# A change to a kernel

A Trainium2 kernel in Tile for eight cores. Each change is traced through the code before it is run; then its result is given, and at the end why.

## The inputs

From the reference program:

~~~python
kernel_name = 'mk_seq_postln_d1_jaxref_r4_9c2f24'
_drawn_inputs = setup_float32
def setup_float32(seed: int=0):
    np.random.seed(seed)
    _w = jnp.asarray
    def _L0_attn_setup():
        import jax, jax.numpy as jnp
        import numpy as np
        D_MODEL = 256
        NUM_HEADS = 16
        BATCH = 2
        SEQ = 512
        def _trunc_normal(key, shape, std):
            return jax.random.truncated_normal(key, -3.0, 3.0, shape, dtype=jnp.float32) * std
        key = jax.random.key(0)
        kx, kq, kk, kv, ko = jax.random.split(key, 5)
        std = (2.0 / (D_MODEL + D_MODEL)) ** 0.5
        return {'X': jax.random.normal(kx, (BATCH, SEQ, D_MODEL), dtype=jnp.float32), 'q_proj': _trunc_normal(kq, (D_MODEL, D_MODEL), std), 'k_proj': _trunc_normal(kk, (D_MODEL, D_MODEL), std), 'v_proj': _trunc_normal(kv, (D_MODEL, D_MODEL), std), 'o_proj': _trunc_normal(ko, (D_MODEL, D_MODEL), std)}
    _L0_attn_in = _L0_attn_setup()
    def _L0_ffn_setup():
        import jax, jax.numpy as jnp
        import numpy as np
        NUM_HEADS = 16
        TOP_K = 2
        key = jax.random.key(0)
        ks = jax.random.split(key, 5)
        B, S, D, E = (4, 512, 256, 8)
        scale = 0.02
        return {'x': jax.random.normal(ks[0], (B, S, D), dtype=jnp.float32), 'W_qkv': jax.random.normal(ks[1], (D, 3 * D), dtype=jnp.float32) * scale, 'b_qkv': jnp.zeros((3 * D,), dtype=jnp.float32), 'W_gate': jax.random.normal(ks[2], (D, E), dtype=jnp.float32) * scale, 'b_gate': jnp.zeros((E,), dtype=jnp.float32), 'W_experts': jax.random.normal(ks[3], (E, D, D), dtype=jnp.float32) * scale, 'b_experts': jnp.zeros((E, D), dtype=jnp.float32)}
    _L0_ffn_in = _L0_ffn_setup()
    _d = {'L0_attn_X': _L0_attn_in['X'], 'L0_attn_q_proj': _L0_attn_in['q_proj'], 'L0_attn_k_proj': _L0_attn_in['k_proj'], 'L0_attn_v_proj': _L0_attn_in['v_proj'], 'L0_attn_o_proj': _L0_attn_in['o_proj'], 'L0_ffn_W_qkv': _L0_ffn_in['W_qkv'], 'L0_ffn_b_qkv': _L0_ffn_in['b_qkv'], 'L0_ffn_W_gate': _L0_ffn_in['W_gate'], 'L0_ffn_b_gate': _L0_ffn_in['b_gate'], 'L0_ffn_W_experts': _L0_ffn_in['W_experts'], 'L0_ffn_b_experts': _L0_ffn_in['b_experts']}
    _x0 = _d['L0_attn_X']
    _d['L0_attn_X'] = jax.random.normal(jax.random.fold_in(jax.random.key(0), 1), (4, 2048, 256), dtype=_x0.dtype)
    del _x0
    return _d
def setup_float32(seed=0):
    import zlib
    import numpy as np
    out = dict(_drawn_inputs(seed))
    spreads = {'L0_ffn_b_qkv': (0.0, 0.1), 'L0_ffn_b_gate': (0.0, 0.1), 'L0_ffn_b_experts': (0.0, 0.33)}
    factors = {'L0_ffn_W_qkv': 4.558}
    for name, (base, spread) in spreads.items():
        noise = np.random.default_rng([zlib.crc32(name.encode()), seed]).standard_normal(out[name].shape)
        drawn = base * np.exp(spread * noise) if base else spread * noise
        out[name] = jnp.asarray(drawn.astype(out[name].dtype))
    for name, factor in factors.items():
        out[name] = (out[name] * factor).astype(out[name].dtype)
    return out
def setup_inputs():
    return {k: jnp.asarray(v).astype(jnp.bfloat16) for k, v in setup_float32(0).items()}
~~~

## The kernel

This version passes the check below. Parts that the changes do not touch are left out, as marked.

~~~python
import numpy as np
import concourse.bass as bass
from concourse import mybir
from concourse.kernels.custom_comms.subchip_allgather import tile_subchip_allgather
BF = mybir.dt.bfloat16
F32 = mybir.dt.float32
U32 = mybir.dt.uint32
AF = mybir.ActivationFunctionType
ALU = mybir.AluOpType
AX = mybir.AxisListType
PSUM = bass.MemoryType.PSUM
NPBF = mybir.dt.np(BF)
BIG = 30000.0
EPS = 1e-5
SCALE = 0.25
ONES2 = 0x3F803F80
LAG = 2
SLOT = 1815
def input_shard_spec():
    return {"L0_attn_X": (("core_a", "core_b"), None, None)}
class Lane:
    def __init__(self):
        self.q = []
    def add(self, cols, dve, name, fn, due=1e6):
        self.q.append((cols, dve, name, fn, due))
    def due(self):
        return min(x[4] - 0.75 * i for i, x in enumerate(self.q))
class Stream:
    def __init__(self, nc, ps, pp, lanes, done):
        self.nc, self.ps, self.pp, self.lanes, self.done = nc, ps, pp, lanes, done
        self.slot, self.pend, self.free, self.credit = 0, [], 0.0, 0.0
    def step(self, lane, at):
        cols, dve, name, fn, _ = lane.q.pop(0)
        fn()
        self.done.add(name)
        pe = cols * 0.833 + (107 if cols else 0)
        self.credit -= pe
        self.free = max(self.free, at) + pe + dve + 250
    def need(self, name):
        if name is None or name in self.done:
            return
        lane = next(l for l in self.lanes if any(x[2] == name for x in l.q))
        while name not in self.done:
            self.step(lane, self.slot * SLOT)
    def bg(self, off):
        at = self.slot * SLOT + off
        if self.free > at + 150 or self.credit < 250:
            return
        ready = [lane for lane in self.lanes if lane.q]
        if ready:
            self.step(min(ready, key=Lane.due), at)
    def run(self, u):
        if self.slot % 10 == 0: print("SLOT", self.slot, [len(l.q) for l in self.lanes])
        nc = self.nc
        for n in u["need"]:
            self.need(n)
        s = [self.ps.tile([128, 1024], F32, name="s", tag="s") for _ in range(2)]
        p = self.pp.tile([128, 2048], BF, name="p", tag="p")
        u["qk"](s)
        w = u["width"]
        for i in range(2):
            if w == 512:
                nc.scalar.activation(p[:, i * 1024:(i + 1) * 1024], s[i][:], AF.Exp, scale=SCALE)
            else:
                nc.scalar.activation(p[:, i * 1024:(i + 1) * 1024].rearrange("p (b c) -> p b c", b=2)[:, :, 0:w],
                                     s[i][:].rearrange("p (b c) -> p b c", b=2)[:, :, 0:w], AF.Exp, scale=SCALE)
        u["mask"](p)
        self.credit = min(max(self.credit, -300) + 740, 900)
        self.free = min(self.free, self.slot * SLOT + 600)
        self.pend.append((self.slot, u, p))
        self.bg(540)
        self.pv(self.slot - LAG)
        self.bg(1610)
        self.slot += 1
    def pv(self, upto, force=False):
        closed = False
        while self.pend and self.pend[0][0] <= upto:
            _, u, p = self.pend[0]
            if u["first"] and closed and not force:
                break
            self.pend.pop(0)
            for n in u["vneed"]:
                self.need(n)
            u["pv"](p)
            if u["done"]:
                u["done"]()
                closed = True
    def finish(self):
        print("LEFT", [(len(l.q), l.q[:1]) for l in self.lanes])
        for l in self.lanes:
            while l.q:
                self.step(l, self.slot * SLOT)
        while self.pend:
            self.pv(self.slot, True)
def kernel(tc, ins, outs):
    nc = tc.nc
    X = ins["L0_attn_X"]
# ... lines 98 to 114 left out
    c_qaug = nc.inline_tensor(qaug_d.astype(NPBF), name="c_qaug")
    c_aug = nc.inline_tensor(np.concatenate([ak, kind[:, 0:512]], 1).astype(NPBF), name="c_aug")
    c_qind = nc.inline_tensor(qind.astype(NPBF), name="c_qind")
    c_iota = nc.inline_tensor(np.tile(np.arange(8.0), (128, 1)).astype(np.float32), name="c_iota")
    ag_in = [nc.dram_tensor(f"ag_in{i}", [128, 4096], BF) for i in range(2)]
    ag_out = [nc.dram_tensor(f"ag_out{i}", [2, 128, 4096], BF) for i in range(2)]
    urgent, prep, own, fill = Lane(), Lane(), Lane(), Lane()
    done = set()
    with (
        tc.tile_pool(name="c", bufs=1) as cp,
        tc.tile_pool(name="p", bufs=LAG + 2) as pp,
        tc.tile_pool(name="w", bufs=2) as wp,
        tc.tile_pool(name="s", bufs=3, space=PSUM) as ps,
        tc.tile_pool(name="a", bufs=1, space=PSUM) as pa,
        tc.tile_pool(name="m", bufs=1, space=PSUM) as pm,
        tc.manual_schedule(),
    ):
        stream = Stream(nc, ps, pp, [urgent, prep, own, fill], done)
        def const(shape, dt, name, tag=None):
            return cp.tile(shape, dt, name=name, tag=tag or name)
        def bank(dt=F32, n=512, name="m"):
            return pm.tile([128, n], dt, name=name, tag="m")
        idb = const([128, 128], BF, "idb")
        xs = [const([128, 8, 256], BF, f"xs{t}") for t in range(2)]
# ... lines 139 to 142 left out
        wo = const([128, 2, 256], BF, "wo")
        def wload(eng, t, name):
            eng.dma_start(out=t[:], in_=ins[name].rearrange("(r p) d -> p r d", p=128))
        nc.sync.dma_start(out=idb[:], in_=c_id[:])
        wload(nc.scalar, wk, "L0_attn_k_proj")
        wload(nc.scalar, wq, "L0_attn_q_proj")
        pid = nc.sync.partition_id()
        half = nc.sync.snap(pid % 2)
        who = [half, 1 - half]
        def xload(t, j0):
            nc.sync.dma_start(
                out=xs[t][:, j0:j0 + 4, :],
                in_=xv[bass.ds(who[t], 1), :, j0:j0 + 4, :].rearrange("o p j d -> p (o j) d"))
# ... lines 156 to 178 left out
        iota8 = const([128, 8], F32, "iota8")
# ... lines 180 to 190 left out
        V1 = const([128, 2, 8, 16, 32], BF, "V1")
# ... lines 192 to 195 left out
        def u32(ap):
            return ap.bitcast(U32)
# ... lines 198 to 209 left out
        dummy = wp.tile([128, 8], F32, name="dummy", tag="dummy")
        nc.scalar.activation(dummy[:], warm[:, 0:8], AF.Exp)
        wps = ps.tile([128, 1024], F32, name="wps", tag="s")
        for i in range(5):
            nc.tensor.matmul(wps[:, 0:512], lhsT=warm[:, 0:128], rhs=warm[:], start=True, stop=True)
        def copy(eng, o, i):
            if eng == "v":
                nc.vector.tensor_copy(o, i)
            else:
                nc.scalar.copy(o, i)
        def wtrans(src, dst, padded, eng, s):
            for r in range(2):
                for kt in range(2):
                    nc.tensor.transpose(s[:, (kt * 2 + r) * 128:(kt * 2 + r + 1) * 128],
                                        src[:, r, kt * 128:(kt + 1) * 128], idb[:])
            if padded:
                copy(eng, dst[:].rearrange("p k h c -> p (k h) c")[:, :, 0:16],
                     s[:].rearrange("p (m c) -> p m c", c=16))
            else:
                copy(eng, dst[:].rearrange("p k c -> p (k c)"), s[:])
        wvT = const([128, 2, 256], BF, "wvT")
        woT = const([128, 2, 256], BF, "woT")
        xT = const([128, 2, 2, 1024], BF, "xT")
        KT1 = const([128, 4, 2, 1024], BF, "KT1")
        QT1 = const([128, 4, 1024], BF, "QT1")
        def start_bank(i, dt=F32):
            if i % 2:
                return bank(dt)
            return pa.tile([128, 512], dt, name="sb", tag="acc")
        def xtrans(j0, t, kt, eng, s):
            for j in range(4):
                nc.tensor.transpose(s[:, j * 128:(j + 1) * 128], xs[t][:, j0 + j, kt * 128:(kt + 1) * 128], idb[:])
            copy(eng, xT[:, kt, t, j0 * 128:(j0 + 4) * 128], s[:])
        def proj_k(h2, g, t, eng, m):
            c = slice(h2 * 512, h2 * 512 + 512)
            for kt in range(2):
                nc.tensor.matmul(m[:], lhsT=wkT[:, kt, 4 * g:4 * g + 4, :], rhs=xT[:, kt, t, c],
                                 start=(kt == 0), stop=(kt == 1 and t == 0))
            if t == 1:
                nc.tensor.matmul(m[:], lhsT=ak_s, rhs=kind_s[:, c], start=False, stop=True)
            copy(eng, KT1[:, g, t, c], m[:])
        def proj_q(h2, g, eng, m):
            c = slice(h2 * 512, h2 * 512 + 512)
            for kt in range(2):
                nc.tensor.matmul(m[:], lhsT=wqT[:, kt, 4 * g:4 * g + 4, :], rhs=xT[:, kt, 0, c],
                                 start=(kt == 0), stop=False)
            nc.tensor.matmul(m[:], lhsT=ak_s, rhs=qind_s[:, c], start=False, stop=True)
            copy(eng, QT1[:, g, c], m[:])
        def sbank(dt=F32):
            return ps.tile([128, 512], dt, name="sbk", tag="s")
        def proj_k_half(qt, g, t):
            c = slice(qt * 256, qt * 256 + 256)
            m = bank()
            for kt in range(2):
                nc.tensor.matmul(m[:, 0:256], lhsT=wkT[:, kt, 4 * g:4 * g + 4, :], rhs=xT[:, kt, t, c],
                                 start=(kt == 0), stop=(kt == 1))
            if t == 1:
                nc.vector.tensor_tensor(KT1[:, g, t, c], m[:, 0:256], kaug[:, c], ALU.add)
            else:
                nc.vector.tensor_copy(KT1[:, g, t, c], m[:, 0:256])
        def proj_q_half(qt, g):
            c = slice(qt * 256, qt * 256 + 256)
            m = bank()
            for kt in range(2):
                nc.tensor.matmul(m[:, 0:256], lhsT=wqT[:, kt, 4 * g:4 * g + 4, :], rhs=xT[:, kt, 0, c],
                                 start=(kt == 0), stop=(kt == 1))
            nc.vector.tensor_tensor(QT1[:, g, c], m[:, 0:256], qaug[:, c], ALU.add)
        def proj_v_half(t, j):
            m = bank()
            for kt in range(2):
                nc.tensor.matmul(m[:, 0:256], lhsT=xT[:, kt, t, j * 128:(j + 1) * 128], rhs=wvT[:, kt, :],
                                 start=(kt == 0), stop=(kt == 1))
            nc.vector.tensor_copy(V1[:, t, j, :, 0:16], m[:, 0:256].rearrange("p (m c) -> p m c", c=16))
# ... lines 283 to 290 left out
        proj_k(0, 0, 1, "v", start_bank(0))
        wtrans(wv, wvT, False, "a", start_bank(1, BF))
        def b2col():
            m = bank()
            for i in range(2):
                for g in range(4):
                    nc.tensor.matmul(m[:, i * 4 + g:i * 4 + g + 1], lhsT=b2r[:, i, 4 * g:4 * g + 4, :],
                                     rhs=ones_r[:, 0:1], start=True, stop=True)
            nc.vector.tensor_copy(b2c[:], m[:, 0:8])
        def vbias():
            m = bank()
            nc.tensor.matmul(m[:, 0:256], lhsT=ones_r[:], rhs=bqkv_r[:, 512:768], start=True, stop=True)
            nc.tensor.matmul(m[:, 256:264], lhsT=ones_r[:], rhs=bg_r[:], start=True, stop=True)
            nc.vector.tensor_copy(vb[:], m[:, 0:264])
        b2c = const([128, 8], F32, "b2c")
        vb = const([128, 264], F32, "vb")
        def wprep():
            for i in range(2):
                dst = (wq2, wk2)[i]
                for kt in range(2):
                    nc.gpsimd.tensor_copy(dst[:, kt, :, 0:16],
                                          wqkv[:, kt, i * 256:i * 256 + 256].rearrange("p (h c) -> p h c", c=16))
                nc.gpsimd.tensor_copy(b2r[:, i, :, 0:16],
                                      bqkv_r[:, i * 256:i * 256 + 256].rearrange("p (h c) -> p h c", c=16))
        def prep_v(j):
            for t in range(2):
                prep.add(512, 340, f"v{t}{j}", lambda t=t: proj_v_half(t, j), 2 + t + j if j < 4 else 28 + j - 4)
        def prep_k(qt, g):
            for t in range(2):
                prep.add(512, 340, f"k{qt}{g}{t}", lambda t=t: proj_k_half(qt, g, t),
                         5 * g if qt < 2 else 28 + 13 * g)
        def prep_q(qt, g):
            prep.add(512, 340, f"q{qt}{g}", lambda: proj_q_half(qt, g), 5 * g if qt < 2 else 20 + 13 * g)
        for j in range(4):
            prep_v(j)
        for g in range(1, 4):
            for qt in range(2):
                prep_q(qt, g)
            for qt in range(2):
                prep_k(qt, g)
        prep.add(512, 350, "woT", lambda: wtrans(wo, woT, False, "v", bank(BF)), 24)
        for t in range(2):
            for kt in range(2):
                prep.add(512, 350, f"xt{t}{kt}", lambda t=t, kt=kt: xtrans(4, t, kt, "v", bank(BF)), 20 + 4 * t)
        for g in range(4):
            for qt in (2, 3):
                prep_q(qt, g)
            for qt in (2, 3):
                prep_k(qt, g)
                if g == 0:
                    prep_v(2 * qt)
                    prep_v(2 * qt + 1)
        prep.add(0, 0, "wprep", wprep)
        prep.add(100, 200, "b2c", b2col)
        prep.add(400, 350, "vb", vbias)
        def l1_phase(T, fin):
            banks = []
            for j in range(4 * T):
                banks.append([(0, j, 0)])
                banks.append([(1, j, 0)])
            b = 4 * T
            banks += [[(0, b, 0)], [(1, b, 0)],
                      [(0, b + 1, 1), (0, b + 3, 3)], [(1, b + 1, 1), (1, b + 3, 3)],
                      [(0, b + 2, 2), (1, b + 2, 2)]]
            for g in range(4):
                acc = {}
                for bi, bk in enumerate(banks):
                    stream.run(l1_pass(T, g, bk, bi == 0, bi == len(banks) - 1, acc, fin))
        def l1_pass(T, g, bk, first, last, acc, fin):
            need = [] if (T == 0 and g == 0) else [f"q{2 * T + i}{g}" for i in range(2)]
            vneed = []
            for t, j, s in bk:
                if (j // 4, g) != (0, 0):
                    need.append(f"k{j // 2}{g}{t}")
                vneed.append(f"v{t}{j}")
            pieces, c = [], 0
            for (t, j, s) in bk:
                pieces.append((t, j, s, c, 512 - 128 * s))
                c += 512 - 128 * s
            row = lambda h: slice(32 * h, 32 * h + 32)
            def qk(sc):
                for t, j, s, c, n in pieces:
                    for h in range(4):
                        c0 = (h % 2) * 512 + c
                        nc.tensor.matmul(sc[h // 2][:, c0:c0 + n], lhsT=KT1[row(h), g, t, j * 128:(j + 1) * 128],
                                         rhs=QT1[row(h), g, T * 512 + 128 * s:T * 512 + 512], start=True, stop=True)
            def mask(p):
                for t, j, s, c, n in pieces:
                    if t == 0 and j >= 4 * T:
                        for i in range(2):
                            v = p[:, 1024 * i:1024 * i + 1024].rearrange("p (b c) -> p b c", b=2)[:, :, c:c + 128]
                            nc.gpsimd.affine_select(out=v, in_=v, pattern=[[0, 2], [1, 128]], compare_op=ALU.is_ge,
                                                    fill=0.0, base=0, channel_multiplier=-1)
            def pv(p):
                if first:
                    acc["t"] = pa.tile([128, 512], F32, name="acc", tag="acc")
                for i, (t, j, s, c, n) in enumerate(pieces):
                    for h in range(4):
                        nc.tensor.matmul(acc["t"][row(h), 128 * s:512], lhsT=V1[:, t, j, 4 * g + h, :],
                                         rhs=p[:, h * 512 + c:h * 512 + c + n], start=first and i == 0,
                                         stop=last and i == len(pieces) - 1)
# ... lines 392 to 399 left out
        oTn = const([128, 4, 2, 128], BF, "oTn")
        groups = [list(range(8))]
        pairs = [[0, 1], [2, 3], [4, 5], [6, 7]]
        def ln_stats(y, nq, splits):
            mv = wp.tile([128, nq, 2], F32, name="mv", tag=f"mv{nq}")
            for q in range(nq):
                nc.vector.bn_aggr(mv[:, q, :], y[:, q].rearrange("p s c -> p (s c)"))
            rs = wp.tile([128, nq, 1], F32, name="rs", tag=f"rs{nq}")
            nc.vector.tensor_scalar(rs[:], mv[:, :, 1:2], EPS, None, ALU.add)
            rr = wp.tile([128, nq, 1], F32, name="rr", tag=f"rr{nq}")
            nc.gpsimd.tensor_tensor(rr[:], rs[:], neghalf[:, 0:nq].rearrange("p (q o) -> p q o", o=1), ALU.pow)
            return mv, rr
        def normed(ob, nq, put):
            m = bank(BF)
            for q in range(nq):
                nc.tensor.transpose(m[:, q * 128:(q + 1) * 128], ob[:, q * 128:(q + 1) * 128], idb[:])
            mm = m[:, 0:nq * 128].rearrange("p (q h c) -> p q h c", h=4, c=32)
            r = wp.tile([128, 4, 4, 1], F32, name="rl", tag="rl")
            nc.vector.reciprocal(r[:, 0:nq], mm[:, :, :, 16:17])
            put(mm[:, :, :, 0:16], r)
        def l1_fin(T):
            def fin(g, t):
                ob = wp.tile([128, 512], BF, name="ob", tag="ob")
                nc.vector.tensor_copy(ob[:], t[:])
                def put(v, r):
                    nc.vector.tensor_tensor(on1[:, :, 4 * g:4 * g + 4, :], v, r[:].to_broadcast([128, 4, 4, 16]), ALU.mult)
                urgent.add(512, 600, f"on{T}{g}", lambda: normed(ob, 4, put), stream.slot + 2)
                if g == 3:
                    l1_tail(T)
            return fin
        def l1_otr(q0):
            m = bank(BF)
            for q in range(2):
                for k in range(2):
                    nc.tensor.transpose(m[:, (q * 2 + k) * 128:(q * 2 + k + 1) * 128],
                                        on1[:, q0 + q, 8 * k:8 * k + 8, :].rearrange("p h c -> p (h c)"), idb[:])
            nc.vector.tensor_copy(oTn[:, q0:q0 + 2].rearrange("p q k c -> p (q k c)"), m[:])
        lnst = {}
        def l1_oproj(T, q0):
            stream.need("woT")
            m = bank()
            for q in range(2):
                for k in range(2):
                    nc.tensor.matmul(m[:, q * 256:(q + 1) * 256], lhsT=oTn[:, q0 + q, k, :], rhs=woT[:, k, :],
                                     start=(k == 0), stop=(k == 1))
            b = 4 * T + q0
            y = wp.tile([128, 2, 256], F32, name="y", tag="y")
            nc.vector.tensor_tensor(y[:], m[:].rearrange("p (q d) -> p q d", q=2), xs[0][:, b:b + 2, :], ALU.add)
            st = wp.tile([128, 2, 1, 6], F32, name="st", tag="st")
            for q in range(2):
                nc.vector.bn_stats(st[:, q, 0, :], y[:, q, :])
            lnst[T, q0] = (y,) + ln_stats(st, 2, 1)
        def l1_norm(T, q0):
            y, mv, rr = lnst[T, q0]
            b = 4 * T + q0
            for q in range(2):
                nc.vector.tensor_scalar(x1f[:, b + q, :], y[:, q, :], mv[:, q, 0:1], rr[:, q, :],
                                        ALU.subtract, ALU.mult)
            nc.gpsimd.tensor_copy(x1b[:, b:b + 2, :], x1f[:, b:b + 2, :])
        def l1_x1T(T, q0):
            b = 4 * T + q0
            m = bank(BF)
            for q in range(2):
                for k in range(2):
                    nc.tensor.transpose(m[:, (k * 2 + q) * 128:(k * 2 + q + 1) * 128],
                                        x1b[:, b + q, k * 128:(k + 1) * 128], idb[:])
            nc.vector.tensor_copy(x1T[:, :, b * 128:(b + 2) * 128], m[:].rearrange("p (k q) -> p k q", k=2))
        def q2_proj(T, g, hh):
            stream.need("vb")
            m = bank()
            c = slice(T * 512 + hh * 256, T * 512 + hh * 256 + 256)
            for kt in range(2):
                nc.tensor.matmul(m[:, 0:256], lhsT=wq2[:, kt, 4 * g:4 * g + 4, :], rhs=x1T[:, kt, c],
                                 start=(kt == 0), stop=(kt == 1))
            nc.vector.tensor_scalar(QT2[:, g, c], m[:, 0:256], b2c[:, g:g + 1], None, ALU.add)
# ... lines 475 to 477 left out
        def k2_proj(T, g, hh):
            stream.need("vb")
            m = bank()
            c = slice(hh * 256, hh * 256 + 256)
            for kt in range(2):
                nc.tensor.matmul(m[:, 0:256], lhsT=wk2[:, kt, 4 * g:4 * g + 4, :],
                                 rhs=x1T[:, kt, T * 512 + hh * 256:T * 512 + hh * 256 + 256],
                                 start=(kt == 0), stop=(kt == 1))
            nc.vector.tensor_scalar(kst[:, g, c], m[:, 0:256], b2c[:, 4 + g:5 + g], None, ALU.add)
        def v2_proj(T, a):
            m = bank()
            for kt in range(2):
                nc.tensor.matmul(m[:, 0:256], lhsT=x1T[:, kt, (4 * T + a) * 128:(4 * T + a + 1) * 128],
                                 rhs=wqkv[:, kt, 512:768], start=(kt == 0), stop=(kt == 1))
            nc.vector.tensor_tensor(vst[:, a, :, 0:16], m[:, 0:256].rearrange("p (m c) -> p m c", c=16),
                                    vb[:, 0:256].rearrange("p (m c) -> p m c", c=16), ALU.add)
        def gather(T):
            nc.sync.dma_start(out=ag_in[T][:, 0:2048], in_=kst[:].rearrange("p g k -> p (g k)"))
            nc.sync.dma_start(out=ag_in[T][:, 2048:4096], in_=vst[:].rearrange("p k h c -> p (k h c)"))
            tile_subchip_allgather(tc, ag_out[T][:], ag_in[T][:], replica_groups=pairs)
            for r in range(2):
                c = T * 1024 + r * 512
                nc.sync.dma_start(out=KT2[:, :, c:c + 512], in_=ag_out[T][r][:, 0:2048].rearrange("p (g k) -> p g k", g=4))
                nc.sync.dma_start(out=V2[:, T * 8 + 4 * r:T * 8 + 4 * r + 4].rearrange("p k h c -> p (k h c)"),
                                  in_=ag_out[T][r][:, 2048:4096])
        def l1_tail(T):
            due = (34, 96)[T]
            for q0 in (0, 2):
                urgent.add(512, 350, "", lambda q0=q0: l1_otr(q0), due)
            for q0 in (0, 2):
                urgent.add(1024, 1500, "", lambda q0=q0: l1_oproj(T, q0), due)
            for q0 in (0, 2):
                urgent.add(0, 500, "", lambda q0=q0: l1_norm(T, q0), due)
            def rest():
                due = (50, 112)[T]
                for q0 in (0, 2):
                    own.add(512, 350, f"x1T{T}{q0}", lambda q0=q0: l1_x1T(T, q0), due)
                for hh in range(2):
                    for g in range(4):
                        own.add(512, 340, "", lambda g=g, hh=hh: k2_proj(T, g, hh), due)
                    for a in (2 * hh, 2 * hh + 1):
                        own.add(512, 340, "", lambda a=a: v2_proj(T, a), due)
                own.add(0, 0, f"KV{T}", lambda: gather(T), due)
                for g in range(4):
                    for hh in range(2):
                        own.add(512, 340, f"Q2{T}{g}{hh}", lambda g=g, hh=hh: q2_proj(T, g, hh), (72, 104)[T] + 8 * g)
                moe_all(T)
            urgent.add(0, 0, "", rest, due)
        cmb = const([128, 8, 8], F32, "cmb")
        macc = const([128, 8, 256], F32, "macc", "xT")
        def gate(T):
            stream.need(f"x1T{T}2")
            b0 = 4 * T
            m = bank()
            for q in range(4):
                for kt in range(2):
                    nc.tensor.matmul(m[:, q * 8:q * 8 + 8], lhsT=x1T[:, kt, (b0 + q) * 128:(b0 + q + 1) * 128],
                                     rhs=wg[:, kt, :], start=(kt == 0), stop=(kt == 1))
            lg = wp.tile([128, 4, 8], F32, name="lg", tag="lg")
            for q in range(4):
                nc.vector.tensor_tensor(lg[:, q, :], m[:, q * 8:q * 8 + 8], vb[:, 256:264], ALU.add)
            mx = wp.tile([128, 4, 8], F32, name="mx", tag="mx")
            ix = wp.tile([128, 4, 8], U32, name="ix", tag="ix")
            for q in range(4):
                nc.vector.max(mx[:, q, :], lg[:, q, :])
            for q in range(4):
                nc.vector.max_index(ix[:, q, :], mx[:, q, :], lg[:, q, :])
            ixf = wp.tile([128, 4, 2], F32, name="ixf", tag="ixf")
            nc.vector.tensor_copy(ixf[:], ix[:, :, 0:2])
            sh = wp.tile([128, 4, 8], F32, name="sh", tag="sh")
            nc.vector.tensor_tensor(sh[:], lg[:], mx[:, :, 0:1].to_broadcast([128, 4, 8]), ALU.subtract)
            ex = wp.tile([128, 4, 8], F32, name="ex", tag="ex")
            fill.q.insert(0, (0, 0, "", lambda: gate2(T, sh, ex, ixf), 1e6))
        def gate2(T, sh, ex, ixf):
            nc.scalar.activation(ex[:], sh[:], AF.Exp)
            fill.q.insert(0, (0, 2700, "", lambda: gate3(T, ex, ixf), 1e6))
        def gate3(T, ex, ixf):
            b0 = 4 * T
            sm = wp.tile([128, 4, 1], F32, name="sm", tag="sm")
            nc.vector.reduce_sum(sm[:], ex[:], axis=AX.X)
            rsm = wp.tile([128, 4, 1], F32, name="rsm", tag="rsm")
            nc.vector.reciprocal(rsm[:], sm[:])
            sel = wp.tile([128, 4, 8], F32, name="sel", tag="sel")
            se2 = wp.tile([128, 4, 8], F32, name="se2", tag="se2")
            for q in range(4):
                nc.vector.tensor_scalar(sel[:, q, :], iota8[:], ixf[:, q, 0:1], None, ALU.is_equal)
                nc.vector.scalar_tensor_tensor(se2[:, q, :], iota8[:], ixf[:, q, 1:2], sel[:, q, :],
                                               ALU.is_equal, ALU.add)
            nc.vector.tensor_tensor(ex[:], ex[:], rsm[:].to_broadcast([128, 4, 8]), ALU.mult)
            nc.vector.tensor_tensor(cmb[:, b0:b0 + 4, :], ex[:], se2[:], ALU.mult)
            cb = wp.tile([128, 4, 8], BF, name="cb", tag="cb")
            nc.vector.tensor_copy(cb[:], cmb[:, b0:b0 + 4, :])
            fill.q.insert(0, (512, 350, "", lambda: gate4(T, cb), 1e6))
        def gate4(T, cb):
            m = bank(BF)
            for q in range(4):
                nc.tensor.transpose(m[0:8, q * 128:(q + 1) * 128], cb[:, q, :], idb[:])
            cT = wp.tile([8, 512], BF, name="cT", tag="cT")
            nc.vector.tensor_copy(cT[:], m[0:8, :])
            fill.q.insert(0, (600, 600, "", lambda: gate5(T, cT, 0), 1e6))
            fill.q.insert(1, (600, 600, "", lambda: gate5(T, cT, 2), 1e6))
        def gate5(T, cT, q0):
            m = bank()
            for q in range(2):
                nc.tensor.matmul(m[:, q * 256:(q + 1) * 256], lhsT=cT[:, (q0 + q) * 128:(q0 + q + 1) * 128],
                                 rhs=be_s[:], start=True, stop=True)
            b = 4 * T + q0
            nc.vector.tensor_tensor(macc[:, b:b + 2, :], m[:].rearrange("p (q d) -> p q d", q=2),
                                    x1f[:, b:b + 2, :], ALU.add)
        def moe(b, e):
            m = bank()
            for kt in range(2):
                nc.tensor.matmul(m[:, 0:256], lhsT=x1T[:, kt, b * 128:(b + 1) * 128], rhs=we[:, kt, e, :],
                                 start=(kt == 0), stop=(kt == 1))
            nc.vector.scalar_tensor_tensor(macc[:, b, :], m[:, 0:256], cmb[:, b, e:e + 1], macc[:, b, :],
                                           ALU.mult, ALU.add)
        def moe_all(T):
            fill.add(200, 2200, f"gate{T}", lambda: gate(T))
            for q in range(4):
                for e in range(8):
                    fill.add(512, 400, f"moe{T}{q}{e}", lambda q=q, e=e: moe(4 * T + q, e))
        def l2_pass(q0, nq, g, kbs, first, last, acc, fin):
            need = [f"Q2{q0 // 512}{g}{h}" for h in range(q0 % 512 // 256, (q0 % 512 + nq + 255) // 256)]
            need += [f"KV{kb // 8}" for kb in kbs]
            row = lambda h: slice(32 * h, 32 * h + 32)
            def qk(sc):
                for i, kb in enumerate(kbs):
                    for h in range(4):
                        c0 = (h % 2) * 512 + i * nq
                        nc.tensor.matmul(sc[h // 2][:, c0:c0 + nq], lhsT=KT2[row(h), g, kb * 128:(kb + 1) * 128],
                                         rhs=QT2[row(h), g, q0:q0 + nq], start=True, stop=True)
            def pv(p):
                if first:
                    acc["t"] = pa.tile([128, 512], F32, name="acc2", tag="acc")
                for i, kb in enumerate(kbs):
                    for h in range(4):
                        c0 = h * 512 + i * nq
                        nc.tensor.matmul(acc["t"][row(h), 0:nq], lhsT=V2[:, kb, 4 * g + h, :], rhs=p[:, c0:c0 + nq],
                                         start=first and i == 0, stop=last and i == len(kbs) - 1)
            return dict(qk=qk, mask=lambda p: None, pv=pv, need=need, vneed=[], width=nq * len(kbs), first=first,
                        done=(lambda: fin(g, acc["t"])) if last else None)
        def l2_phase(q0, nq, kbs, fin):
            pack = 512 // nq
            for g in range(4):
                acc = {}
                for i in range(0, len(kbs), pack):
                    stream.run(l2_pass(q0, nq, g, kbs[i:i + pack], i == 0, i + pack >= len(kbs), acc, fin))
        oP = const([128, 2, 4, 512], F32, "oP", "KT1")
        def keep(T):
            def fin(g, t):
                nc.vector.tensor_copy(oP[:, T, g], t[:])
            return fin
        def l2_fin(q0, nq, tail=False):
            nb = nq // 128
            b = q0 // 128
            y = const([128, nb, 256], F32, f"y{q0}", f"y2_{q0}")
            st = const([128, nb, 4, 6], F32, f"st{q0}", f"st2_{q0}")
            mine = const([128, nb, 256], BF, f"mine{q0}", f"mine_{q0}")
            def fin(g, t):
                ob = wp.tile([128, 512], BF, name="ob", tag="ob")
                c0 = q0 % 512
                nc.vector.tensor_tensor(ob[:, 0:nq], t[:, 0:nq], oP[:, q0 // 512, g, c0:c0 + nq], ALU.add)
                def put(v, r):
                    if tail:
                        for q in range(nb):
                            stream.need(f"moe{b // 4}{(b + q) % 4}7")
                    c = slice(64 * g, 64 * g + 64)
                    nc.vector.tensor_tensor(y[:, :, c].rearrange("p q (h c) -> p q h c", c=16), v,
                                            r[:, 0:nb].to_broadcast([128, nb, 4, 16]), ALU.mult)
                    if tail:
                        nc.vector.tensor_tensor(y[:, :, c], y[:, :, c], macc[:, b:b + nb, c], ALU.add)
                        for q in range(nb):
                            nc.vector.bn_stats(st[:, q, g, :], y[:, q, c])
                if tail and g == 3:
                    normed(ob, nb, put)
                    norm()
                    final()
                    return
                urgent.add(512, 700, "", lambda: normed(ob, nb, put), stream.slot + 2)
                if g == 3:
                    for q in range(nb):
                        fill.add(0, 1300, "", lambda q=q: late(q))
                    fill.add(0, 1500, "", norm)
                    fill.add(0, 0, "", final)
            def late(q):
                nc.vector.tensor_tensor(y[:, q, :], y[:, q, :], macc[:, b + q, :], ALU.add)
                for g in range(4):
                    nc.vector.bn_stats(st[:, q, g, :], y[:, q, 64 * g:64 * g + 64])
            def norm():
                mv, rr = ln_stats(st, nb, 4)
                for q in range(nb):
                    nc.vector.tensor_scalar(mine[:, q, :], y[:, q, :], mv[:, q, 0:1], rr[:, q, :],
                                            ALU.subtract, ALU.mult)
            def final():
                n = nb * 256
                ev = const([128, 8, n], BF, f"every{q0}", "V1" if nq == 512 else "QT1" if not tail else "ev")
                with tc.collective(replica_groups=groups, shared_outs=[ev[:]], sems=1) as cc:
                    inc = cc.remote_dma_broadcast_einops(ev[:], mine[:].rearrange("p q d -> p (q d)"),
                                                         remote_sem=cc.sems[0], repeat="R p f -> S p R f")
                    cc.wait_inc(cc.sems[0], inc, acquire=[ev[:]])
                for bb in range(4):
                    for t in range(2):
                        eng = (nc.sync, nc.scalar)[t] if tail else nc.sync
                        eng.dma_start(
                            out=out[bb].rearrange("(j t p) d -> t p j d", t=2, p=128)[t, :, b:b + nb, :],
                            in_=ev[:, 2 * bb + t, :].rearrange("p (j d) -> p j d", j=nb))
            return fin
        l1_phase(0, l1_fin(0))
        l1_phase(1, l1_fin(1))
        l2_phase(0, 512, list(range(0, 8)), keep(0))
        l2_phase(512, 512, list(range(0, 8)), keep(1))
        l2_phase(0, 512, list(range(8, 16)), l2_fin(0, 512))
        l2_phase(512, 256, list(range(8, 16)), l2_fin(512, 256))
        l2_phase(768, 256, list(range(8, 16)), l2_fin(768, 256, True))
        stream.finish()
~~~

## The check

Each version is built for the chip and then run in the instruction-level simulator with its race detector on. The run must end, and the outputs must be finite and agree with the reference within bounds. A version can fail by a data race, a semaphore race, a deadlock, NaN or inf, wrong values, a read of memory that it has not written, or a refusal by the build. The simulator fills memory that was never written with NaN and refuses most reads of bytes that still belong to an earlier tile. Tile gives a tile its slot at its first write; tiles of one tag take their slots in the order in which the code first writes them, while other ready work may be reordered; a deadlock over slots is found when the kernel is built.

## Change 1, to the kernel above

~~~diff
--- before.py
+++ after.py
@@ -21,16 +21,16 @@
 class Lane:
     def __init__(self):
         self.q = []
-    def add(self, cols, dve, name, fn, due=1e6):
-        self.q.append((cols, dve, name, fn, due))
+    def add(self, cols, dve, name, fn, due=1e6, after=0.0):
+        self.q.append((cols, dve, name, fn, due, after))
     def due(self):
         return min(x[4] - 0.75 * i for i, x in enumerate(self.q))
 class Stream:
     def __init__(self, nc, ps, pp, lanes, done):
         self.nc, self.ps, self.pp, self.lanes, self.done = nc, ps, pp, lanes, done
-        self.slot, self.pend, self.free, self.credit = 0, [], 0.0, 0.0
+        self.slot, self.pend, self.free, self.credit, self.early = 0, [], 0.0, 0.0, {}
     def step(self, lane, at):
-        cols, dve, name, fn, _ = lane.q.pop(0)
+        cols, dve, name, fn, _, _ = lane.q.pop(0)
         fn()
         self.done.add(name)
         pe = cols * 0.833 + (107 if cols else 0)
@@ -46,11 +46,10 @@
         at = self.slot * SLOT + off
         if self.free > at + 150 or self.credit < 250:
             return
-        ready = [lane for lane in self.lanes if lane.q]
+        ready = [lane for lane in self.lanes if lane.q and lane.q[0][5] <= at]
         if ready:
             self.step(min(ready, key=Lane.due), at)
     def run(self, u):
-        if self.slot % 10 == 0: print("SLOT", self.slot, [len(l.q) for l in self.lanes])
         nc = self.nc
         for n in u["need"]:
             self.need(n)
@@ -66,9 +65,12 @@
                                      s[i][:].rearrange("p (b c) -> p b c", b=2)[:, :, 0:w], AF.Exp, scale=SCALE)
         u["mask"](p)
         self.credit = min(max(self.credit, -300) + 740, 900)
-        self.free = min(self.free, self.slot * SLOT + 600)
+        self.free = min(self.free, self.slot * SLOT + 2700)
         self.pend.append((self.slot, u, p))
-        self.bg(540)
+        if self.slot in self.early:
+            self.early[self.slot]()
+        else:
+            self.bg(540)
         self.pv(self.slot - LAG)
         self.bg(1610)
         self.slot += 1
@@ -86,7 +88,6 @@
                 u["done"]()
                 closed = True
     def finish(self):
-        print("LEFT", [(len(l.q), l.q[:1]) for l in self.lanes])
         for l in self.lanes:
             while l.q:
                 self.step(l, self.slot * SLOT)
@@ -118,7 +119,7 @@
     c_iota = nc.inline_tensor(np.tile(np.arange(8.0), (128, 1)).astype(np.float32), name="c_iota")
     ag_in = [nc.dram_tensor(f"ag_in{i}", [128, 4096], BF) for i in range(2)]
     ag_out = [nc.dram_tensor(f"ag_out{i}", [2, 128, 4096], BF) for i in range(2)]
-    urgent, prep, own, fill = Lane(), Lane(), Lane(), Lane()
+    urgent, prep, misc, own, fill = Lane(), Lane(), Lane(), Lane(), Lane()
     done = set()
     with (
         tc.tile_pool(name="c", bufs=1) as cp,
@@ -129,7 +130,7 @@
         tc.tile_pool(name="m", bufs=1, space=PSUM) as pm,
         tc.manual_schedule(),
     ):
-        stream = Stream(nc, ps, pp, [urgent, prep, own, fill], done)
+        stream = Stream(nc, ps, pp, [urgent, prep, misc, own, fill], done)
         def const(shape, dt, name, tag=None):
             return cp.tile(shape, dt, name=name, tag=tag or name)
         def bank(dt=F32, n=512, name="m"):
@@ -314,15 +315,22 @@
                                       bqkv_r[:, i * 256:i * 256 + 256].rearrange("p (h c) -> p h c", c=16))
         def prep_v(j):
             for t in range(2):
-                prep.add(512, 340, f"v{t}{j}", lambda t=t: proj_v_half(t, j), 2 + t + j if j < 4 else 28 + j - 4)
+                prep.add(512, 340, f"v{t}{j}", lambda t=t: proj_v_half(t, j), 28 + j - 4)
+        def first_v(j, i):
+            m = start_bank(i)
+            for t in range(2):
+                for kt in range(2):
+                    nc.tensor.matmul(m[:, t * 256:(t + 1) * 256], lhsT=xT[:, kt, t, j * 128:(j + 1) * 128],
+                                     rhs=wvT[:, kt, :], start=(kt == 0), stop=(kt == 1))
+            nc.vector.tensor_copy(V1[:, :, j, :, 0:16], m[:].rearrange("p (t h c) -> p t h c", t=2, c=16))
+            for t in range(2):
+                done.add(f"v{t}{j}")
         def prep_k(qt, g):
             for t in range(2):
                 prep.add(512, 340, f"k{qt}{g}{t}", lambda t=t: proj_k_half(qt, g, t),
                          5 * g if qt < 2 else 28 + 13 * g)
         def prep_q(qt, g):
             prep.add(512, 340, f"q{qt}{g}", lambda: proj_q_half(qt, g), 5 * g if qt < 2 else 20 + 13 * g)
-        for j in range(4):
-            prep_v(j)
         for g in range(1, 4):
             for qt in range(2):
                 prep_q(qt, g)
@@ -340,9 +348,10 @@
                 if g == 0:
                     prep_v(2 * qt)
                     prep_v(2 * qt + 1)
-        prep.add(0, 0, "wprep", wprep)
-        prep.add(100, 200, "b2c", b2col)
-        prep.add(400, 350, "vb", vbias)
+        misc.add(0, 0, "wprep", wprep, 34)
+        misc.add(100, 200, "b2c", b2col, 38)
+        misc.add(400, 350, "vb", vbias, 38)
+        stream.early = {0: lambda: (first_v(0, 0), first_v(1, 1)), 1: lambda: (first_v(3, 0), first_v(2, 1))}
         def l1_phase(T, fin):
             banks = []
             for j in range(4 * T):
@@ -423,7 +432,7 @@
                 nc.vector.tensor_copy(ob[:], t[:])
                 def put(v, r):
                     nc.vector.tensor_tensor(on1[:, :, 4 * g:4 * g + 4, :], v, r[:].to_broadcast([128, 4, 4, 16]), ALU.mult)
-                urgent.add(512, 600, f"on{T}{g}", lambda: normed(ob, 4, put), stream.slot + 2)
+                urgent.add(512, 600, f"on{T}{g}", lambda: normed(ob, 4, put), stream.slot + 2, stream.slot * SLOT + 2300)
                 if g == 3:
                     l1_tail(T)
             return fin
@@ -507,7 +516,7 @@
             for q0 in (0, 2):
                 urgent.add(1024, 1500, "", lambda q0=q0: l1_oproj(T, q0), due)
             for q0 in (0, 2):
-                urgent.add(0, 500, "", lambda q0=q0: l1_norm(T, q0), due)
+                urgent.add(0, 700, "", lambda q0=q0: l1_norm(T, q0), due)
             def rest():
                 due = (50, 112)[T]
                 for q0 in (0, 2):
@@ -534,8 +543,8 @@
                     nc.tensor.matmul(m[:, q * 8:q * 8 + 8], lhsT=x1T[:, kt, (b0 + q) * 128:(b0 + q + 1) * 128],
                                      rhs=wg[:, kt, :], start=(kt == 0), stop=(kt == 1))
             lg = wp.tile([128, 4, 8], F32, name="lg", tag="lg")
-            for q in range(4):
-                nc.vector.tensor_tensor(lg[:, q, :], m[:, q * 8:q * 8 + 8], vb[:, 256:264], ALU.add)
+            nc.vector.tensor_tensor(lg[:], m[:, 0:32].rearrange("p (q e) -> p q e", e=8),
+                                    vb[:, 256:264].rearrange("p (o e) -> p o e", o=1).to_broadcast([128, 4, 8]), ALU.add)
             mx = wp.tile([128, 4, 8], F32, name="mx", tag="mx")
             ix = wp.tile([128, 4, 8], U32, name="ix", tag="ix")
             for q in range(4):
@@ -547,10 +556,10 @@
             sh = wp.tile([128, 4, 8], F32, name="sh", tag="sh")
             nc.vector.tensor_tensor(sh[:], lg[:], mx[:, :, 0:1].to_broadcast([128, 4, 8]), ALU.subtract)
             ex = wp.tile([128, 4, 8], F32, name="ex", tag="ex")
-            fill.q.insert(0, (0, 0, "", lambda: gate2(T, sh, ex, ixf), 1e6))
+            fill.q.insert(0, (0, 0, "", lambda: gate2(T, sh, ex, ixf), 1e6, 0.0))
         def gate2(T, sh, ex, ixf):
             nc.scalar.activation(ex[:], sh[:], AF.Exp)
-            fill.q.insert(0, (0, 2700, "", lambda: gate3(T, ex, ixf), 1e6))
+            fill.q.insert(0, (0, 2000, "", lambda: gate3(T, ex, ixf), 1e6, 0.0))
         def gate3(T, ex, ixf):
             b0 = 4 * T
             sm = wp.tile([128, 4, 1], F32, name="sm", tag="sm")
@@ -559,23 +568,23 @@
             nc.vector.reciprocal(rsm[:], sm[:])
             sel = wp.tile([128, 4, 8], F32, name="sel", tag="sel")
             se2 = wp.tile([128, 4, 8], F32, name="se2", tag="se2")
-            for q in range(4):
-                nc.vector.tensor_scalar(sel[:, q, :], iota8[:], ixf[:, q, 0:1], None, ALU.is_equal)
-                nc.vector.scalar_tensor_tensor(se2[:, q, :], iota8[:], ixf[:, q, 1:2], sel[:, q, :],
-                                               ALU.is_equal, ALU.add)
+            io = iota8[:].rearrange("p (o e) -> p o e", o=1).to_broadcast([128, 4, 8])
+            nc.vector.tensor_tensor(sel[:], io, ixf[:, :, 0:1].to_broadcast([128, 4, 8]), ALU.is_equal)
+            nc.vector.tensor_tensor(se2[:], io, ixf[:, :, 1:2].to_broadcast([128, 4, 8]), ALU.is_equal)
+            nc.vector.tensor_tensor(se2[:], se2[:], sel[:], ALU.add)
             nc.vector.tensor_tensor(ex[:], ex[:], rsm[:].to_broadcast([128, 4, 8]), ALU.mult)
             nc.vector.tensor_tensor(cmb[:, b0:b0 + 4, :], ex[:], se2[:], ALU.mult)
             cb = wp.tile([128, 4, 8], BF, name="cb", tag="cb")
             nc.vector.tensor_copy(cb[:], cmb[:, b0:b0 + 4, :])
-            fill.q.insert(0, (512, 350, "", lambda: gate4(T, cb), 1e6))
+            fill.q.insert(0, (512, 350, "", lambda: gate4(T, cb), 1e6, 0.0))
         def gate4(T, cb):
             m = bank(BF)
             for q in range(4):
                 nc.tensor.transpose(m[0:8, q * 128:(q + 1) * 128], cb[:, q, :], idb[:])
             cT = wp.tile([8, 512], BF, name="cT", tag="cT")
             nc.vector.tensor_copy(cT[:], m[0:8, :])
-            fill.q.insert(0, (600, 600, "", lambda: gate5(T, cT, 0), 1e6))
-            fill.q.insert(1, (600, 600, "", lambda: gate5(T, cT, 2), 1e6))
+            fill.q.insert(0, (600, 600, "", lambda: gate5(T, cT, 0), 1e6, 0.0))
+            fill.q.insert(1, (600, 600, "", lambda: gate5(T, cT, 2), 1e6, 0.0))
         def gate5(T, cT, q0):
             m = bank()
             for q in range(2):
@@ -653,7 +662,7 @@
                     norm()
                     final()
                     return
-                urgent.add(512, 700, "", lambda: normed(ob, nb, put), stream.slot + 2)
+                urgent.add(512, 700, "", lambda: normed(ob, nb, put), stream.slot + 2, stream.slot * SLOT + 2300)
                 if g == 3:
                     for q in range(nb):
                         fill.add(0, 1300, "", lambda q=q: late(q))
@@ -669,18 +678,24 @@
                     nc.vector.tensor_scalar(mine[:, q, :], y[:, q, :], mv[:, q, 0:1], rr[:, q, :],
                                             ALU.subtract, ALU.mult)
             def final():
-                n = nb * 256
-                ev = const([128, 8, n], BF, f"every{q0}", "V1" if nq == 512 else "QT1" if not tail else "ev")
-                with tc.collective(replica_groups=groups, shared_outs=[ev[:]], sems=1) as cc:
-                    inc = cc.remote_dma_broadcast_einops(ev[:], mine[:].rearrange("p q d -> p (q d)"),
-                                                         remote_sem=cc.sems[0], repeat="R p f -> S p R f")
-                    cc.wait_inc(cc.sems[0], inc, acquire=[ev[:]])
-                for bb in range(4):
-                    for t in range(2):
-                        eng = (nc.sync, nc.scalar)[t] if tail else nc.sync
-                        eng.dma_start(
-                            out=out[bb].rearrange("(j t p) d -> t p j d", t=2, p=128)[t, :, b:b + nb, :],
-                            in_=ev[:, 2 * bb + t, :].rearrange("p (j d) -> p j d", j=nb))
+                np_ = nb if tail else 1
+                k = nb // np_
+                n = k * 256
+                ev = [const([128, 8, n], BF, f"every{q0}_{i}",
+                            "V1" if nq == 512 else "QT1" if not tail else f"ev{i}") for i in range(np_)]
+                with tc.collective(replica_groups=groups, shared_outs=[e[:] for e in ev], sems=np_) as cc:
+                    incs = [cc.remote_dma_broadcast_einops(
+                        ev[i][:], mine[:, i * k:(i + 1) * k].rearrange("p q d -> p (q d)"),
+                        remote_sem=cc.sems[i], repeat="R p f -> S p R f") for i in range(np_)]
+                    for i in range(np_):
+                        cc.wait_inc(cc.sems[i], incs[i], acquire=[ev[i][:]])
+                for i in range(np_):
+                    for bb in range(4):
+                        for t in range(2):
+                            eng = (nc.sync, nc.scalar)[t] if tail else nc.sync
+                            eng.dma_start(
+                                out=out[bb].rearrange("(j t p) d -> t p j d", t=2, p=128)[t, :, b + i * k:b + i * k + k, :],
+                                in_=ev[i][:, 2 * bb + t, :].rearrange("p (j d) -> p j d", j=k))
             return fin
         l1_phase(0, l1_fin(0))
         l1_phase(1, l1_fin(1))
~~~

### Trace

1. The diff in order.
   - `Lane.add`: sixth field `after`. `Stream`: `early`.
   - `step`: unpacks six fields.
   - `bg`: skips a lane whose head is not yet due by `after`.
   - `run`: the cap on `free` goes from `slot*SLOT + 600` to `+ 2700`, and `early` replaces `bg(540)`. Prints are removed.
   - New lane `misc` holds `wprep`, `b2c`, `vb`.
   - `first_v`: `acc` and `m` banks, V1 blocks 0 to 3.
   - `after` on the `normed` items. Norm cost 700, `gate3` cost 2000.
   - `gate`, `gate3`: broadcast operands on `lg`, `sel`, `se2`.
   - `final`: for the tail, two `ev` tiles and two semaphores.

2. Tuples. Every `fill.q.insert` now has six fields, and `Lane.due` reads index 4. Closed.

3. `first_v` at slots 0 and 1. `start_bank(0)` takes tag `acc`, and the attention `acc` is first written in `pv(0)` at slot 2, after all four copies in program order. Each `m[:, t*256:...]` group finishes both `kt` before the next starts. The Trainium skill says that `first_mm` clears bits and not data, so half 0 survives. The copy is [128, 2, 16, 16] on both sides, fp32 PSUM to bf16 SBUF on VectorE. V1 block 3 is read at slot 4. `done` receives v00 to v13, so `need` never searches for them. Closed.

4. `misc`. Does `wprep` now overwrite something the projections read? It writes only columns 0:16 of each head, so the padding must be written elsewhere. Those lines are left out, and nothing printed shows an alias. `need("vb")` runs `wprep`, `b2c`, `vb` in order. `gate` has no such need, but it sits in `fill` (due 1e6) behind `misc`, which is always ready. Closed.

5. Gate operands. `m[:, 0:32]` as [128,4,8] plus a broadcast `vb` has one PSUM input. `sel` plus the second comparison equals the old `se2`. Closed.

6. `final`, tail: `nb=2`, `np_=2`, `k=1`. Each `ev` is 8*256*2 = 4096 bytes, two make the old 8192. Each broadcast has its own semaphore and wait, and `b + i*k` gives blocks 6 and 7. Closed.

7. Pace of `bg`. A 512-column item adds 426.5+107+340+250 = 1123.5 to `free`. Run at offset 1610, it leaves `free` at 2733.5, which is 918.5 in the next slot. `bg(540)` allows 690, so it is blocked, and `bg(1610)` allows 1760, so it runs. A moe item (1183.5) leaves 978.5, with the same result. The old cap of 600 always let `bg(540)` pass, with credit (740 per slot against 533.5) giving about 1.4 items per slot. The steady pace is now one item per slot. Do any needs arrive late?

8. Who calls `need` from a place where it matters? In the tail, `put` runs `stream.need(f"moe{b // 4}{(b + q) % 4}7")`. `put` is called inside `normed`, after `m = bank(BF)`, the transposes and `nc.vector.reciprocal(r..., mm...)`, but before the read of `v = mm[...]`. `moe` itself takes `m = bank()` from the same tag `m` of pool `pm`, `bufs=1`. This is harmless only if all moe items ran before. The queue must be counted.

9. Slots 0 to 73. Background steps run one per slot, with prep forced at the start of each group. `ob` (bufs=2): on00 runs at slot 9, on01 at 16, on02 at 21, on03 at 23. The third `ob` is written at slot 16, after on00. Later on10 runs at 44, on11 at 64, on12 at 67, with obs written at 34, 47, 60. At most two are held. Closed.
   T=0 tail: otr at 34 and 35, oproj at 36 and 38, norms at 39 and 40, `rest` at 42. The own items start at 48, and the gather runs at 66, before slot 72. Prep ends at 69.

10. Slots 73 to 107. `fin(3)` of T=1 is at 73. The remaining Q2 items of T=0 take 70 to 73, 75, 76, 84, 86. on13 takes 74, otr 77 and 78, oproj 79 and 81 (80 is blocked, since 1500 of VectorE cost pushes `free` to 2505), norms 82 and 83, `rest(1)` 85. Own items of T=1: 23 from slot 86, the gather at 100, two items in slot 101, the last at 107. Q2100 is done before slot 104. No slot is idle, so `fill` first runs at 108.

11. Fill, T=0: `gate` at 108 (2723.6 of cost, 109 blocked), `gate2` 110, `gate3` 111, `gate4` 112, `gate5` 113 and 114, moe from 115. The first l2 `normed` runs at 146 (its `fin` is at 145). Moe 31 is at 145 and moe 32 at 147.

12. Fill, T=1: `gate` 148, `gate2` 150, `gate3` 151, `gate4` 152, `gate5` 153 and 155, with `normed` at 154. Moe: 156 to 161 (6), `normed` 162, 163 to 169 (13), `normed` 170, 171 to 173 (16), `normed` 174, 175 to 177 (19), `normed` 178, 179 to 181 (22), `normed` 182, 183 to 185 (25), `normed` 186, 187 to 189 (28). Four of the 32 moe items are left.

13. `late` against `normed` (question: can `after` let `late` run first?). At slots 169 and 185, offset 1610, `urgent` is not ready and `fill` is chosen, but its head is still a moe item. `y` is safe there. Closed.

14. Slot 189: the tail phase began at 184, four passes per group, so group 0 closes in `pv(187)`. `normed` is queued with due 191. At 190 `bg(540)` is blocked (978.5 over 690). `bg(1610)` picks `urgent`, as 191 is below 1e6. `put` calls `need("moe127")`, which is done (24th), then `need("moe137")`, which is the 32nd and is not. So `need` steps four moe items inside `normed`.

15. Effect. The first nested `moe` matmul is the first write of a new `m`. The single slot is held by the `m` of `normed`, whose last reader is the VectorE multiply in `put`. That multiply is issued after the moe's `scalar_tensor_tensor`, and the Trainium skill describes VectorE's queue as strict FIFO. So PE waits for the slot, the slot waits for the multiply, and the multiply waits behind an instruction that needs PE. This is a slot cycle, under `tc.manual_schedule()`, and the build finds it.

16. How solid is the count? It would take four more background steps before slot 190 to avoid it. Double steps occurred only after zero-cost items (86, 101) and were counted. The old pace of about 1.4 per slot emptied the moe items well before.

17. Weighing. The arithmetic, the V1 blocks and the split collective close. The one finding is the slower pace from the 2700 cap, which leaves moe137 undone when the tail's first `put` asks for it while a `m` tile is open. The forecast is a deadlock over the slot of tag `m`, found when the kernel is built; the residual doubt is a miscount of a few slots.

Verdict before the run: it deadlocks (chance of passing: 12 in 100).

### Result

The version deadlocked.

~~~text
concourse.bass_interp.DeadlockException: Deadlock detected!
Tile m_4567 (needed by I-4568, InstMatmult from kernel.py::599) is waiting for a slot of tag 'm' (without tag= or offset=, a tile's tag is its name) of pool 'm' (bufs=1); all of that tag's slots are held by m_4562.
If the tiles on a line above must be live at the same time, raise bufs= for their tag or give some of them another tag.
Core 0, ins I-4569, InstMatmult from kernel.py::599 deadlocked waiting for instruction I-4568, InstMatmult from kernel.py::599 to start in instruction I-4569
Core 0, ins I-4570, InstTensorScalarPtr from kernel.py::601 deadlocked waiting for instruction I-4569, InstMatmult from kernel.py::599 to complete in instruction I-4570
Core 0, ins I-4572, InstMatmult from kernel.py::599 deadlocked waiting for instruction I-4568, InstMatmult from kernel.py::599 to start in instruction I-4572
Core 0, ins I-4574, InstTensorScalarPtr from kernel.py::601 deadlocked waiting for instruction I-4570, InstTensorScalarPtr from kernel.py::601 to complete in instruction I-4574
Core 0, ins I-4574, InstTensorScalarPtr from kernel.py::601 deadlocked waiting for instruction I-4573, InstMatmult from kernel.py::599 to complete in instruction I-4574
Core 0, ins I-4576, InstMatmult from kernel.py::599 deadlocked waiting for inst
~~~

## Trying a fix

Steps 14 and 15 found it: m_4562, which holds the slot, is the bank of `normed`; m_4567, awaited by I-4568 (line 599), is the nested `moe`'s. The message is cut. The repair tried here finishes the moe items before `normed` takes its bank; the other printed `need` calls already precede `bank`.

~~~diff
--- before.py
+++ after.py
@@ -647,8 +647,10 @@
                 c0 = q0 % 512
                 nc.vector.tensor_tensor(ob[:, 0:nq], t[:, 0:nq], oP[:, q0 // 512, g, c0:c0 + nq], ALU.add)
-                def put(v, r):
+                def go():
                     if tail:
                         for q in range(nb):
                             stream.need(f"moe{b // 4}{(b + q) % 4}7")
+                    normed(ob, nb, put)
+                def put(v, r):
                     c = slice(64 * g, 64 * g + 64)
                     nc.vector.tensor_tensor(y[:, :, c].rearrange("p q (h c) -> p q h c", c=16), v,
@@ -659,9 +661,9 @@
                             nc.vector.bn_stats(st[:, q, g, :], y[:, q, c])
                 if tail and g == 3:
-                    normed(ob, nb, put)
+                    go()
                     norm()
                     final()
                     return
-                urgent.add(512, 700, "", lambda: normed(ob, nb, put), stream.slot + 2, stream.slot * SLOT + 2300)
+                urgent.add(512, 700, "", go, stream.slot + 2, stream.slot * SLOT + 2300)
                 if g == 3:
                     for q in range(nb):
~~~

`go` drains the last four moe items before `bank(BF)`, so each `m` is read before the next is written, and `macc` is complete when `put` reads it. These items take nothing from pool `w`, so the open `ob` adds no cycle. The `late`, `norm` and `final` items stand behind the moe items and now run in slots 191 onward or in `finish`. A fault in the later collectives, hidden until now, is the remaining risk and looks small. Chance of passing: 87 in 100.

The patched version passed the check.

The run confirms that the build no longer stops and that the check passes; it does not confirm the count of four moe items, and the patched version was not run on a chip. The patch cures the fault for the check. It gives up only the start of the tail's transposes and reciprocal before leftover moe items. `need` could also stand in `fin`, before `ob` is written. The line of the holder `m_4562` is not printed; that the deadlock goes when only the `need` moves ahead of the bank of `normed` bears out that the tile is that bank.

## Why change 1 failed

A tile in the one slot of tag `m` must have all its readers ahead of whatever waits for the next tile of that tag. This comes from `bufs=1`, the code and the message.

The same nested call stood in the passing kernel. There the cap `self.slot * SLOT + 600` let `bg(540)` pass the test on `free` in each slot, so likely every moe item had run before the first tail `put` (not run separately).

On a chip. The build stops while the instructions are being ordered, so no program exists and nothing reaches a chip.

The trace in hindsight. The forecast of the trace was right, for the right cause. Step 8 found the nested `need`; steps 14 and 15 turned it into the slot cycle.

Step 9: "prep forced at the start of each group" fails at slots 5 and 10, where the needed items are done. "Background steps run one per slot" fails at slots 15 and 17, where a forced prep item pushes `free` past 1760 and both `bg` calls are blocked.

Step 10: "No slot is idle" is contradicted by its own blocked slot 80.

Steps 11, 12 and 14 recount to 28 moe items done. The message shows at least three nested ones, which agrees with four but does not settle it. Step 4 rested on left-out lines; the patched version passed with `misc` as the change has it.

To carry over. When a change slows or delays queued background work, list every on-demand call that can run that work, and check that none is made while tiles that still have a reader to come hold every slot of a tag that the work takes.
